# A change to a kernel

A Trainium2 kernel in Tile. Each change is traced through the code before it is run; then its result is given, and at the end why.

## The inputs

From the reference program:

~~~python
kernel_name = 'mk_adj_preln_d4_adj_64_70db6f'
~~~

The reference program's inputs, by name, type and shape:

~~~text
x: float32 [4096, 64]
adj: float32 [4096, 4096]
L0_gnn_intent_embeds: float32 [4096, 32]
L0_gnn_W_sp: float32 [6, 64, 32]
L0_gnn_a_sp: float32 [6, 64]
L0_gnn_W_int: float32 [2, 64, 32]
L0_gnn_a_int: float32 [2, 64]
L0_gnn_W_out: float32 [256, 64]
L0_gnn_a_out: float32 [128]
L1_gnn_r: float32 [1]
L1_gnn_w_att: float32 [128, 1]
L1_gnn_b_att: float32 [1]
L2_gnn_W: float32 [128, 64]
L2_gnn_b: float32 [64]
L3_gnn_weight: float32 [64, 64]
L3_gnn_bias: float32 [64]
~~~

## The kernel

This version passes the check below. Parts that the changes do not touch are left out, as marked.

~~~python
import math
from itertools import zip_longest
from contextlib import ExitStack, contextmanager
import concourse.bass as bass
import concourse.tile as tile
from concourse import bass_isa, mybir
from concourse.masks import make_identity
from concourse._compat import with_exitstack
F32 = mybir.dt.float32
BF16 = mybir.dt.bfloat16
F16 = mybir.dt.float16
F8 = mybir.dt.float8e4
# ... lines 13 to 22 left out
P = 128
# ... lines 24 to 26 left out
G = 512
# ... lines 28 to 54 left out
NS = HW // G
# ... lines 56 to 89 left out
):
# ... lines 91 to 99 left out
    cpool = ctx.enter_context(tc.tile_pool(name="const", bufs=1))
# ... lines 101 to 103 left out
    ident = cpool.tile([P, P], F32, name="ident")
    make_identity(nc, ident)
# ... lines 106 to 146 left out
    def transpose_to(dst, src, cols, pool, engine_copy):
        ps = pool.tile([P, G], F32, name="tr", tag="misc")
        for b, s in enumerate(src):
            nc.tensor.transpose(ps[:cols, b * P : (b + 1) * P], s, ident)
        engine_copy(dst, ps[:cols, : len(src) * P])
    def row_of(cols, pool):
        ps = pool.tile([P, G], F32, name="row", tag="misc")
        for b in range(GB):
            dg = spool.tile([P, P], F32, name="diag", tag="diag")
            nc.vector.tensor_scalar(dg, ident, cols[:, b : b + 1], None, ALU.mult)
# ... lines 157 to 160 left out
    def by_node(acc, width, pool, ps_pool):
        st = pool.tile([width, G], F32, name="sums", tag="sums", bufs=2)
        nc.scalar.copy(st, acc)
        ps = ps_pool.tile([P, GB, width], F32, name="sumsT", tag="misc")
        for b in range(GB):
            nc.tensor.transpose(ps[:, b, :], st[:, b * P : (b + 1) * P], ident[:width, :width])
# ... lines 167 to 218 left out
    with ExitStack() as l0:
# ... lines 220 to 240 left out
        with ExitStack() as ha:
            hp = ha.enter_context(tc.tile_pool(name="heads", bufs=1))
            work = ha.enter_context(tc.tile_pool(name="hwork", bufs=2))
            ps_acc = ha.enter_context(tc.tile_pool(name="ps_acc", bufs=6, space=PSUM))
# ... lines 245 to 293 left out
            pss = ps.tile([P, HO], F32, name="pss", tag="misc")
# ... lines 295 to 299 left out
            for b in range(NB):
                pw = ps.tile([P, HO + 2 * NH], F32, name="pwh", tag="misc")
# ... lines 302 to 324 left out
            for g in range(NG):
                wrow = work.tile([P, NH, G], F32, name="wrow", tag="wrow")
                for hd in range(NH):
                    pr = ps.tile([P, G], F32, name="prow", tag="misc")
# ... lines 329 to 355 left out
                for b in range(GB):
                    pt = ps.tile([P, NH // 2, P], F32, name="pairsT", tag="misc")
                    for k in range(NH // 2):
                        nc.tensor.transpose(
                            pt[:, k, :], pairs[:, k, b * P : (b + 1) * P], ident
                        )
                    nc.vector.tensor_copy(
                        na[:, b],
                        pt.rearrange("p k (s w) -> p (k s) w", s=2)[:, :, 0:O1],
# ... lines 365 to 371 left out
                for b in range(GB):
# ... lines 373 to 380 left out
                    pw = ps.tile([P, D + 2], F32, name="pwho", tag="misc")
# ... lines 382 to 393 left out
        with ExitStack() as oa:
            hp = oa.enter_context(tc.tile_pool(name="outatt", bufs=1))
            work = oa.enter_context(tc.tile_pool(name="owork", bufs=2))
            ps_acc = oa.enter_context(tc.tile_pool(name="ps_oacc", bufs=2, space=PSUM))
# ... lines 398 to 402 left out
            pss = ps.tile([P, D], F32, name="psso", tag="misc")
# ... lines 404 to 427 left out
    with ExitStack() as l1:
# ... lines 429 to 431 left out
        ps_acc = l1.enter_context(tc.tile_pool(name="ps_vacc", bufs=2, space=PSUM))
        ps_dist = l1.enter_context(tc.tile_pool(name="ps_dist", bufs=2, space=PSUM))
        ps = l1.enter_context(tc.tile_pool(name="ps_l1", bufs=2, space=PSUM))
# ... lines 435 to 520 left out
        with tc.issue_after(last_ln.ins):
            both = nc.scalar.preload_act_table_set("natural_log_exp_and_others")
        with tc.issue_after(both.ins):
# ... lines 524 to 616 left out
    with ExitStack() as l2:
        lp = l2.enter_context(tc.tile_pool(name="l2", bufs=1))
        work = l2.enter_context(tc.tile_pool(name="l2work", bufs=2))
        ps_acc = l2.enter_context(tc.tile_pool(name="ps_nacc", bufs=2, space=PSUM))
        ps = l2.enter_context(tc.tile_pool(name="ps_l2", bufs=3, space=PSUM))
# ... lines 622 to 628 left out
        for g in range(NG):
# ... lines 630 to 648 left out
            pz = ps.tile([P, GB, D], F32, name="pz", tag="misc")
# ... lines 650 to 669 left out
    with ExitStack() as l3:
        lp = l3.enter_context(tc.tile_pool(name="l3", bufs=1))
        work = l3.enter_context(tc.tile_pool(name="l3work", bufs=3))
        ps_acc = l3.enter_context(tc.tile_pool(name="ps_sacc", bufs=2, space=PSUM))
        ps = l3.enter_context(tc.tile_pool(name="ps_l3", bufs=2, space=PSUM))
# ... lines 675 to 689 left out
        after = lp.tile([P, P], BF16, name="after")
        nc.vector.scalar_tensor_tensor(after, ident, -BIG, aft, ALU.mult, ALU.add)
# ... lines 692 to 696 left out
        for g in range(NG):
# ... lines 698 to 701 left out
            pz = ps.tile([P, GB, D], F32, name="psup", tag="misc")
# ... lines 703 to 774 left out
):
# ... lines 776 to 787 left out
    cpool = ctx.enter_context(tc.tile_pool(name="const", bufs=1))
# ... lines 789 to 791 left out
    ident = cpool.tile([P, P], F32, name="ident")
    make_identity(nc, ident)
# ... lines 794 to 865 left out
    def inverse_root(name, v, pool):
# ... lines 867 to 870 left out
        for _ in range(3):
# ... lines 872 to 905 left out
    def layernorm_relu(pool=None, tag="wide"):
        with ExitStack() as ln:
            wide = pool or ln.enter_context(tc.tile_pool(name="ln", bufs=2))
            for bs in halves:
                for _ in norm_steps(bs, wide, tag, act=pool is None):
                    pass
    def transpose_to(dst, src, cols, pool, engine_copy):
        ps = pool.tile([P, G], F32, name="tr", tag="misc")
        for b, s in enumerate(src):
            nc.tensor.transpose(ps[:cols, b * P : (b + 1) * P], s, ident)
        engine_copy(dst, ps[:cols, : len(src) * P])
    def row_of(cols, pool):
        ps = pool.tile([P, G], F32, name="row", tag="misc")
        for b in range(GB):
            dg = spool.tile([P, P], F32, name="diag", tag="diag")
            nc.vector.tensor_scalar(dg, ident, cols[:, b : b + 1], None, ALU.mult)
# ... lines 922 to 925 left out
    def by_node(acc, width, pool, ps_pool):
        st = pool.tile([width, G], F32, name="sums", tag="sums", bufs=2)
        nc.scalar.copy(st, acc)
        ps = ps_pool.tile([P, GB, width], F32, name="sumsT", tag="misc")
        for b in range(GB):
            nc.tensor.transpose(ps[:, b, :], st[:, b * P : (b + 1) * P], ident[:width, :width])
# ... lines 932 to 940 left out
    whop = ctx.enter_context(tc.tile_pool(name="whop", bufs=1))
    who = whop.tile([P, NB, D + 2], F32, name="who")
    with ExitStack() as l0:
# ... lines 944 to 1012 left out
        mask_d = [
            [dram.tile([P, JT, HW], U8, name=f"edges{q}_{hf}") for hf in range(2)]
# ... lines 1015 to 1017 left out
        noedge_d = [
            [dram.tile([P, JT, HW], U8, name=f"noedge{q}_{hf}") for hf in range(2)]
# ... lines 1020 to 1022 left out
        mres = [mpool.tile([P, JT, HW], U8, name="mres", tag="mres") for _ in range(NQ)]
# ... lines 1024 to 1028 left out
        def transfers_after(src, *pairs):
            ins = nc.gpsimd.tensor_copy(tick.bitcast(src.dtype)[:, 0 : src.shape[1]], src)
            with tc.issue_after(ins.ins):
# ... lines 1032 to 1052 left out
        def behind(*marks):
            with ExitStack() as e:
                for i in marks:
                    e.enter_context(tc.issue_after(i))
                yield
# ... lines 1058 to 1063 left out
        def split_edges(pool, srow, negs, edges, n, step=DVE_STEP, others=True, bufs=2):
# ... lines 1065 to 1084 left out
            done_at[:] = [i.ins for i in at[-2:]]
# ... lines 1086 to 1092 left out
        idq = ident.rearrange("p (q c h) -> p q c h", q=4, c=4)
# ... lines 1094 to 1099 left out
        meanq = lp.tile([P, NH, 2, O], F16, name="meanq")
# ... lines 1101 to 1103 left out
        YC_d = dram.tile([NH, P, NB * 2 * O], F16, name="YC_d")
        orow_d = [dram.tile([1, HW], F32, name="orow_d") for _ in halves]
# ... lines 1106 to 1113 left out
        def value_tiles():
            return (
                vpool.tile([P, 4, NB, O], BF16, name="ybh", tag="ybh"),
                vpool.tile([P, NB, 2 * O], F16, name="ych", tag="ych"),
# ... lines 1118 to 1122 left out
        def value_part(hd, yb, yc, bs, src, s, pz):
# ... lines 1124 to 1133 left out
            hi, lo = (
                yc[:, bs, c * O : (c + 1) * O] if s else yb[:, c, bs].bitcast(F16) for c in range(2)
# ... lines 1136 to 1157 left out
        with ExitStack() as pa:
# ... lines 1159 to 1166 left out
            pm = ps.tile([P, HO], F32, name="pmh", tag="misc")
# ... lines 1168 to 1197 left out
            nc.vector.tensor_reduce(
                rows, ident.rearrange("p (q c) -> p q c", q=NS)[:, :, 0], AX.X, ALU.add
# ... lines 1200 to 1204 left out
            with in_order():
                nc.vector.tensor_reduce(fsum, FT[0:F, :], AX.X, ALU.add)
                for g in range(HW // G):
                    pr = (ps, ps2)[g % 2].tile([P, G], F32, name="psr", tag="misc")
# ... lines 1209 to 1212 left out
                for b0 in range(0, NB, 8):
                    pw = (ps, ps2)[b0 // 8 % 2].tile([P, 8, KZ], F32, name="pst", tag="misc")
# ... lines 1215 to 1250 left out
                pzs = [work.tile([P, NB // 2, O], F32, name="pz", tag="pz") for _ in halves]
                fss = [work.tile([P, NB, NH], F32, name="fs", tag="fs") for _ in range(2)]
# ... lines 1253 to 1262 left out
                valued = denominators(0, now[0]).ins
# ... lines 1264 to 1280 left out
        with ExitStack() as ha:
# ... lines 1282 to 1285 left out
            ps_acc = ha.enter_context(tc.tile_pool(name="ps_acc", bufs=1, space=PSUM))
            def row_scores(work, ps):
                sr = x_flat[:, 0 : 2 * G].rearrange("p (k i) -> p k i", k=2)
                for k in range(2):
                    pr = ps.tile([P, G], F32, name="prs", tag="misc")
# ... lines 1291 to 1300 left out
                pss = ps.tile([P, HO], F32, name="pss", tag="misc")
# ... lines 1302 to 1319 left out
            def other_products(k):
# ... lines 1321 to 1323 left out
                for b in range(0, 4, 2):
                    pw = ps.tile([P, 2, NH - 1, O], F32, name="pwh", tag="misc")
# ... lines 1326 to 1342 left out
            def scores_row(i):
                pr = ps.tile([HB, P], F32, name="pro", tag="misc")
                nc.tensor.transpose(pr, who[:, halves[i], D], ident)
# ... lines 1346 to 1348 left out
            def extremes(i, bs):
                t, v = who[:, bs, D + 1], who[:, bs, 0:D]
# ... lines 1351 to 1357 left out
            for hf in range(2):
# ... lines 1359 to 1366 left out
                em4 = work.tile([P, G], F16, name="em4", tag="em4")
                for hd in range(NH):
# ... lines 1369 to 1399 left out
                    ycn = hp.tile([P, NB, 2 * O], F16, name="ycn", tag="ycn")
# ... lines 1401 to 1406 left out
                    accL, accD = (ps_acc.tile([P, G], F32, name=n, tag=n) for n in ("accL", "accD"))
                    parts = [(accB, yb[:, c]) for c in range(3)]
                    if spatial:
                        parts = [(a, yb[:, c].bitcast(F16)) for c, a in enumerate((accB, accL))]
                    parts.append((accD, yb[:, len(parts)]))
                    def add_up(acc, values, moving, start, stop):
                        for k in range(NS):
                            ins = nc.tensor.matmul(
# ... lines 1415 to 1420 left out
                        return ins.ins
                    def empty_rows():
# ... lines 1423 to 1425 left out
                        pf = ps.tile([P, GB, NS, NH], F32, name="pf", tag="misc")
# ... lines 1427 to 1444 left out
                    for j0 in range(0, NB, 2):
# ... lines 1446 to 1459 left out
                        else:
                            with behind(*((valued,) if hf == 0 and first else ())):
# ... lines 1462 to 1473 left out
                        def inside(of_b):
                            for i, j in enumerate(range(j0, j0 + 2)):
                                for n, (acc, y) in enumerate(parts):
                                    if (acc is accB) not in of_b:
                                        continue
                                    ins = add_up(
# ... lines 1480 to 1486 left out
                            return ins
                        if j0 == NB - 2:
                            inside([False])
                            sums = inside([True])
                        elif j0 == 0 and not first:
                            sums = inside([True])
                        else:
                            sums = inside([True, False])
                        for i, j in enumerate(range(j0, j0 + 2)):
                            for c in range(2):
                                cs = slice(c * O, (c + 1) * O)
                                add_up(
                                    accC,
                                    yc[:, j, cs],
                                    lambda k, i=i: C[:, i, k * G : (k + 1) * G],
                                    start=j == 0 and c == 0,
                                    stop=False,
                                )
                                if whole:
                                    add_up(
                                        accC,
                                        ycn[:, j, cs],
                                        lambda k, i=i: B[:, i, k * G : (k + 1) * G],
                                        start=False,
                                        stop=False,
                                    )
                        if first and j0 == 4:
                            dm = ps.tile([P, G], F32, name="dm", tag="misc")
                        if first and j0 >= 4:
                            with behind(sums):
                                for j in range(counted, min(counted + 3, NB)):
                                    add_up(
                                        dm,
                                        YD[:, j].rearrange("p c h -> p (c h)"),
                                        lambda k, j=j: mres[j // JT].bitcast(F8)[
                                            :, j % JT, k * G : (k + 1) * G
                                        ],
                                        start=(j == 0),
                                        stop=(j == NB - 1),
                                    )
                                    counted = j + 1
                        if first and j0 == NB - 6:
                            assert counted == NB
                            with behind(*done_at):
                                empty_rows()
                        if j0 == 0 and not first:
                            inside([False])
                        if hf == 0 and hd > 0 and j0 % (NB // 2) == 8 and later:
                            transfers_after(B.bitcast(U8)[0:1, 0, 0:4], *later.pop(0))
                        if hf == 0 and first and j0 == 8:
                            with behind(sums, *done_at):
                                row_scores(work, ps)
                        if hf == 0 and first and j0 // 2 < NB // 4:
                            with behind(sums, *done_at):
                                other_products(j0 // 2)
                        if hf == 0 and first and j0 == NB // 2:
                            load_products(zt, hd + 1)
                        if j0 >= (NB - 8 if first else NB // 2 - 4):
                            with behind(*done_at):
                                for _ in range(2 if first else 1):
                                    next(coming, None)
                        if j0 >= 2 and pending:
                            next(pending, None)
                        if hf == 1 and hd == 1 and j0 == NB // 2:
                            with behind(*done_at):
                                scores_row(0)
                                extremes(0, halves[0])
                    for c in range(2):
                        for k in range(NS):
                            nc.tensor.matmul(
                                accC[k * O : (k + 1) * O, :],
                                lhsT=meanq[k * O : (k + 1) * O, hd, c, :],
                                rhs=em4[k * O : (k + 1) * O, :],
                                start=False,
                                stop=c == 1,
                            )
                    ev = by_g
                    if spatial:
                        nc.vector.tensor_scalar(ev[:, 1, :], accL, 1.0 / LO, None, ALU.mult)
                    nc.vector.tensor_copy(ev[:, 0, :], accD)
                    if spatial:
                        nc.vector.tensor_tensor(ev[:, 1, :], ev[:, 1, :], accB, ALU.add)
# ... lines 1569 to 1574 stand in the diff
                        num = x.rearrange("p b d -> p (b d)").rearrange("p (b c) -> p b c", b=HB)
                        nm = work.tile([P, HB, O], F32, name="nm", tag="nm")
                        rd = work.tile([P, HB], F32, name="rd", tag="rd", bufs=2)
# ... lines 1578 to 1588 stand in the diff
                        nmg = nm.rearrange("p (k b) o -> p b k o", b=GB)
                        whg = grouped(wh)
                        pt, pt1 = by_block(0), by_block(1)
                        rd2 = work.tile([P, HB], F32, name="rd2", tag="rd2")
                        nc.vector.tensor_reduce(grouped(rd), pt[:, :, :, 0:3], AX.X, ALU.add)
                        nc.vector.tensor_reduce(grouped(rd2), pt[:, :, :, 3:6], AX.X, ALU.add)
                        nc.vector.tensor_tensor(
                            nmg, pt1, whg.unsqueeze(3).to_broadcast([P, GB, NS, O]), ALU.mult
# ... lines 1597 to 1602 stand in the diff
                        nc.vector.tensor_scalar(rd, rd, 1e-30, None, ALU.max)
                        nc.vector.reciprocal(rd, rd)
                        nc.vector.tensor_scalar(rd, rd, Mh[:, hd : hd + 1], None, ALU.mult)
                        nc.vector.tensor_tensor(nmg, nmg, pt, ALU.add)
                        yield
                        nc.vector.tensor_tensor(
                            nm, nm, rd.unsqueeze(2).to_broadcast([P, HB, O]), ALU.mult
                        )
                        ng = by_g[:, 3].rearrange("p (b o) -> p b o", o=O)
                        nc.scalar.activation(ng, nm, AF.Relu, scale=-1.0)
                        relieved = nc.scalar.activation(ng, ng, AF.Exp, scale=-1.0)
                        relieved_at[:] = [relieved.ins]
                        nc.vector.scalar_tensor_tensor(
                            num[:, :, (hd % 4) * O : (hd % 4 + 1) * O], ng, -1.0, nm, ALU.add, ALU.max
                        )
                        if hd % 4 < 3:
                            return
                        yield
                        c = hd // 4
                        def product(bq):
                            pw = ps.tile([P, GB, D + 2], F32, name="pwho", tag="misc")
                            for b in range(GB):
                                made = nc.tensor.matmul(
                                    pw[:, b, :],
                                    lhsT=by_g[:, 3 - bq % 2, b * P : (b + 1) * P],
                                    rhs=rho[:, c, :],
                                    start=True,
                                    stop=True,
                                )
                            last_product[:] = [made.ins]
                            ws = who[:, hf * HB + bq * GB : hf * HB + (bq + 1) * GB, :]
                            if c == 0:
                                nc.vector.tensor_copy(ws, pw)
                            else:
                                nc.vector.tensor_tensor(ws, ws, pw, ALU.add)
                        for bq in range(NS):
                            yield
                            transpose_to(
                                by_g[:, 3 - bq % 2],
                                [num[:, bq * GB + b, :] for b in range(GB)],
                                P,
                                ps,
                                nc.scalar.copy,
                            )
                            if bq:
                                product(bq - 1)
                        yield
                        if final:
                            extremes(1, slice(HB, NB - GB))
                        product(NS - 1)
                    pending = finish_unit()
            for _ in pending:
                pass
            with in_order():
                scores_row(1)
                extremes(2, slice(NB - GB, NB))
            at_end = (relieved_at[0], last_product[0])
        ea.close()
        load_x()
        l0.close()
        lq = ctx.enter_context(tc.tile_pool(name="l1", bufs=1))
        KX = 8
        KA = D + KX
        def scalar_tile(name):
            return lq.tile([P, 1], F32, name=name)
        rt, rabs, sqc, cc = (scalar_tile(n) for n in ("rt", "rabs", "sqc", "cc"))
        nc.gpsimd.dma_start(rt, r_in.unsqueeze(0).to_broadcast([P, 1]))
        c2, m2c, p2c, s2c, cneg, maxn, hrow = (
            scalar_tile(n) for n in ("c2", "m2c", "p2c", "s2c", "cneg", "maxn", "hrow")
        )
        def radii():
            nc.vector.scalar_tensor_tensor(rabs, rt, -1.0, rt, ALU.mult, ALU.max)
            nc.vector.reciprocal(sqc, rabs)
            nc.vector.tensor_tensor(cc, rt, rt, ALU.mult)
            nc.vector.reciprocal(cc, cc)
            nc.vector.tensor_tensor(c2, cc, cc, ALU.mult)
            nc.vector.tensor_scalar(m2c, cc, -2.0, None, ALU.mult)
            nc.vector.tensor_scalar(s2c, sqc, math.sqrt(2.0) * DIST_S, None, ALU.mult)
            nc.vector.tensor_scalar(p2c, cc, 2.0, None, ALU.mult)
            nc.vector.tensor_scalar(cneg, cc, -1.0, None, ALU.mult)
            nc.vector.tensor_scalar(maxn, rabs, 1.0 - PROJ_EPS, None, ALU.mult)
            nc.vector.tensor_scalar(hrow, rabs, 0.5, None, ALU.mult)
            nc.vector.tensor_copy(ident16, ident)
# ... lines 1686 to 1695 left out
        XQ = who[:, :, 0:D1]
        XA_all, LD_all = (lq.tile([P, N], F32, name=n) for n in ("XAf", "LDf"))
        XC, XH, LC, LH = (
            t.bitcast(F16)[0:rows, i * N : (i + 1) * N]
# ... lines 1700 to 1703 left out
        ident16 = lq.tile([P, P], F16, name="ident16")
        MOV = lq.tile([P, N], BF16, name="MOV")
        last_log = []
        def layer1_nodes(bs, work, aug, last=False):
# ... lines 1708 to 1738 left out
            last_log[:] = [nc.scalar.activation(lb, zn, AF.Ln, bias=one_t, scale=-1.0).ins]
# ... lines 1740 to 1745 left out
            e16 = work.tile([P, n, 2, 2], F16, name="e16", tag="e16", bufs=1)
# ... lines 1747 to 1783 left out
        def layer1_sides(bs, bank, aug):
            for b0 in range(bs.start, bs.stop, OB):
                sides = (XC, C_XL, P), (LC, C_XH, P), (XH, C_XH2, KA), (LH, C_XH3, KA)
                for dst, c, cols in sides:
                    pt = bank()
                    for b in range(OB):
                        nc.tensor.transpose(
                            pt[:cols, b * P : (b + 1) * P], aug[:, b0 + b, c : c + cols], ident16
                        )
                    yield dst[:, b0 * P : (b0 + OB) * P], pt[:cols]
        def layer1_scores(bs, ps):
            n = bs.stop - bs.start
            parts = lq.tile([P, 3, n], F32, name="parts")
            p16 = lq.tile([P, 3, n], BF16, name="p16")
            tmp = lq.tile([P, n], F32, name="ptmp")
            lr_d = dram.tile([3, n * P], BF16, name="lr_d")
            nc.vector.tensor_copy(tmp, left[:, bs])
            for c in range(3):
                nc.vector.tensor_copy(p16[:, c], tmp)
                if c < 2:
                    nc.vector.tensor_tensor(tmp, tmp, p16[:, c], ALU.subtract)
            nc.vector.tensor_copy(parts, p16)
            pt = ps.tile([3 * n, P], F32, name="ppt", tag="misc")
            nc.tensor.transpose(pt, parts.rearrange("p c b -> p (c b)"), ident)
            rows = lq.tile([3 * n, P], BF16, name="prows")
            nc.vector.tensor_copy(rows, pt)
            nc.sync.dma_start(lr_d.rearrange("c (b p) -> (c b) p", b=n), rows)
            for r in range(0, 2 * O, O):
                nc.sync.dma_start(MOV[r : r + 3, bs.start * P : bs.stop * P], lr_d)
        HO2 = N // 4
        NK = HO2 // G
        OB = HO2 // P
        el = ctx.enter_context(ExitStack())
        wlast = el.enter_context(tc.tile_pool(name="wlast", bufs=2, side="right"))
        with ExitStack() as ob:
            hp = ob.enter_context(tc.tile_pool(name="outatt", bufs=1))
            work = ob.enter_context(tc.tile_pool(name="owork", bufs=2))
            ps_acc = ob.enter_context(tc.tile_pool(name="ps_oacc", bufs=6, space=PSUM))
            ps = ob.enter_context(tc.tile_pool(name="ps_omisc", bufs=2, space=PSUM))
            vals = who[:, :, 0:D]
            tcol = who[:, :, D + 1]
            nto = hp.tile([P, NB], F32, name="nto")
            wno = hp.tile([P, NB], F32, name="wno")
            td = hp.tile([P, NB], F32, name="td")
            fz = hp.tile([P, 2, NB], F32, name="fzo")
            Qo = hp.tile([P, 1], F32, name="Qo")
            srow = hp.tile([P, N], F32, name="srowo")
            YB = hp.tile([P, NB, 2, D], F16, name="YBo")
            YC = hp.tile([P, NB, 2, D], F16, name="YCo")
            YD1 = hp.tile([P, NB, O], BF16, name="YD1")
            YD2 = hp.tile([P, NB, O], BF16, name="YD2")
            nc.gpsimd.memset(YD1, 0.0)
            nc.gpsimd.memset(YD2, 0.0)
            YCn = hp.tile([P, NB // 8, 2, 2 * D], F16, name="YCn")
            negated = []
            aug = hp.tile([P, NB, C_EL + KX], F16, name="aug")
            meano = hp.tile([P, NK, 2, D], F16, name="meano")
            fold_1 = hp.tile([P, D], F32, name="fold_1")
            nc.vector.tensor_tensor(fold_1, ident[:, 0:D], ident[:, D:], ALU.add)
            fold_3 = hp.tile([P, D], F32, name="fold_3")
            nc.vector.scalar_tensor_tensor(
                fold_3, ident[:, D:], 1.0 / LO, ident[:, 0:D], ALU.mult, ALU.add
            )
            fold_4 = hp.tile([P, 3, NK], F32, name="fold_4")
            idq = ident.rearrange("p (q c) -> p q c", q=4)
            for i in range(2):
                nc.vector.tensor_reduce(
                    fold_4[:, i], idq[:, 0:NK, 3 * i : 3 * i + 3], AX.X, ALU.add
                )
            nc.vector.tensor_reduce(fold_4[:, 2], idq[:, NK:, 0:3], AX.X, ALU.add)
            m3 = spool.tile([P, 4], F32, name="m3")
            for u in range(4):
                us = slice(u % 2 * HO2, (u % 2 + 1) * HO2)
                nc.sync.dma_start(
                    srow[:, u * HO2 : (u + 1) * HO2],
                    orow_d[u // 2][:, us].to_broadcast([P, HO2]),
                )
            for bs in halves:
                nc.vector.tensor_scalar(nto[:, bs], tcol[:, bs], -1.0, None, ALU.mult)
            psv = ps.tile([P, 8, D], F32, name="psv", tag="misc")
            with behind(at_end[1]):
                for g in range(4):
                    nc.tensor.matmul(
                        psv,
                        lhsT=ones,
                        rhs=vals[:, g * 8 : (g + 1) * 8],
                        start=(g == 0),
                        stop=(g == 3),
                    )
# ... lines 1873 to 1878 stand in the diff
                nc.scalar.activation(fz[:, 1], td, AF.Exp, scale=ALPHA)
                nc.vector.tensor_tensor(Mo, m3[:, 2:3], m3[:, 3:4], ALU.max)
                nc.vector.tensor_scalar(Mo, Mo, 1e-30, None, ALU.max)
                nc.vector.reciprocal(Qo, Mo)
                nc.vector.tensor_scalar(Qo, Qo, VAL, None, ALU.mult)
                def parts(bs, i):
                    n = bs.stop - bs.start
                    fq = work.tile([P, NB // 4], F32, name="fq", tag="fq")[:, 0:n]
                    nc.vector.tensor_scalar(fq, fz[:, i, bs], Qo, None, ALU.mult)
                    pz = work.tile([P, NB // 4, D], F32, name="pzo", tag="pzo")[:, 0:n]
                    nc.vector.tensor_tensor(pz, vals[:, bs], over(fq, D), ALU.mult)
                    yield 1
                    y = (YB, YC)[i]
                    nc.scalar.copy(y[:, bs, 0], pz)
                    yield 1
                    nc.vector.tensor_tensor(y[:, bs, 1] if i else pz, pz, y[:, bs, 0], ALU.subtract)
                    yield 1
                    if i == 0:
                        nc.scalar.activation(y[:, bs, 1], pz, AF.Copy, scale=LO)
                        yield 1
                    elif bs.stop % 8 == 0:
                        b = bs.stop - 6
                        negated.append(
                            nc.vector.tensor_scalar(
                                YCn[:, b // 8],
                                YC[:, b : b + 2].rearrange("p i s d -> p i (s d)"),
                                -1.0,
                                None,
                                ALU.mult,
                            )
                        )
                def factors(i):
                    fs = work.tile([P, NB], F32, name="fso", tag="fso")
                    nc.vector.tensor_scalar(fs, fz[:, i], VAL, None, ALU.mult)
                    yield 1
                    p3 = [YD1[:, :, 3 * i + c] for c in range(3)]
                    for c in range(2):
                        nc.scalar.copy(p3[c], fs)
                        yield 1
                        nc.vector.tensor_tensor(fs if c == 0 else p3[2], fs, p3[c], ALU.subtract)
                        yield 1
                staggered(parts(slice(0, 2), 0), parts(slice(0, 2), 1))
                staggered(parts(slice(2, 8), 0), parts(slice(2, 8), 1), factors(0), factors(1))
                nc.vector.tensor_copy(YD2[:, :, 0:3], YD1[:, :, 3:6])
                for b in range(8, NB, 8):
                    staggered(*(parts(slice(b, b + 8), i) for i in range(2)))
                nc.vector.tensor_scalar(
                    wno, who[:, :, D], m3[:, 0:1], EXP_CAP, ALU.add, ALU.min
                )
                nc.scalar.activation(wno, wno, AF.Exp, scale=1.0 - ALPHA)
                wsum = spool.tile([P, D], F32, name="wsum")
                nc.vector.tensor_reduce(wsum, psv.rearrange("p b d -> p d b"), AX.X, ALU.add)
                mean = hp.tile([P, NK, D], F32, name="omean")
                nc.vector.tensor_scalar(mean[:, 0], wsum, Qo, 1.0 / N, ALU.mult, ALU.mult)
                for k in reversed(range(NK)):
                    r = (NK + k) * O
                    nc.vector.tensor_scalar(
                        mean[:, k], mean[:, 0], ident[:, r : r + 1], None, ALU.mult
                    )
                nc.scalar.copy(meano[:, :, 0, :], mean)
                nc.vector.tensor_tensor(
                    meano[:, :, 1, :], mean, meano[:, :, 0, :], ALU.subtract
                )
                sp = spool.tile([P, 1], F32, name="spo")
                nc.vector.tensor_tensor(sp, m3[:, 0:1], m3[:, 1:2], ALU.add)
                nc.vector.tensor_scalar(bad[:, 4 * NB + 1 : 4 * NB + 2], sp, SPREAD, None, ALU.is_gt)
            with tc.issue_after(negated[-1].ins):
                radii()
            def finish_unit(u, evs, between=lambda: None):
                evD, evB, evC = evs[0], evs[1 : 1 + NK], evs[1 + NK :]
                w2 = wno[:, u * OB : (u + 1) * OB].rearrange("p (k b) -> p b k", k=NK)
                pd = ps.tile([P, GB, 3, NK], F32, name="pdo", tag="misc")
                for b in range(GB):
                    nc.tensor.matmul(
                        pd[:, b].rearrange("p i k -> p (i k)"),
                        lhsT=evD[:, b * P : (b + 1) * P],
                        rhs=fold_4.rearrange("p i k -> p (i k)"),
                        start=True,
                        stop=True,
                    )
# ... lines 1959 to 1969 left out
                moved = []
                for k in range(NK):
                    nm = work.tile([P, GB, D], F32, name="nmo", tag="nmo")
                    for ev, fold, first in ((evB[k], fold_3, True), (evC[k], fold_1, False)):
                        pn = ps.tile([P, GB, D], F32, name="pno", tag="misc")
                        for b in range(GB):
                            nc.tensor.matmul(
                                pn[:, b, :],
                                lhsT=ev[:, b * P : (b + 1) * P],
# ... lines 1979 to 1989 left out
                    moved.append(nm)
                for k, nm in enumerate(moved):
# ... lines 1992 to 1995 left out
            for u in range(4):
                us = slice(u * HO2, (u + 1) * HO2)
                hs = slice((u % 2) * HO2, (u % 2 + 1) * HO2)
                accB, accC = (
                    [ps_acc.tile([P, G], F32, name="acco", tag="acc") for _ in range(NK)]
                    for _ in range(2)
                )
                dd = ps_acc.tile([P, G], F32, name="ddo", tag="acc")
                for q in range(NQ):
# ... lines 2005 to 2007 left out
                    for t in range(0, JT, 2):
# ... lines 2009 to 2011 left out
                        with behind(*(at_end[:1] if u == 0 and j0 < 4 else ())):
# ... lines 2013 to 2023 left out
                        if t:
                            with behind(*done_at):
# ... lines 2026 to 2030 left out
                            if u == 1 and j0 == 2:
                                with behind(kept.ins):
# ... lines 2033 to 2048 left out
                    with behind(sums.ins):
# ... lines 2050 to 2070 left out
                    elif u:
                        for _ in range(2):
                            next(beside, None)
                assert not u or next(beside, None) is None
                if u == 3:
                    layer1_scores(slice(0, NB - OB), ps)
                    with behind(*last_log):
# ... lines 2078 to 2080 left out
                em = work.tile([P, G], F16, name="emo", tag="emo", bufs=1)
                nc.vector.tensor_scalar(em, evD, 0.0, None, ALU.is_equal)
                evs = [evD]
                for k in range(NK):
                    ev = work.tile([P, G], F32, name="evB", tag="evB", bufs=NK)
                    (nc.vector.tensor_copy if k else nc.scalar.copy)(ev, accB[k])
                    evs.append(ev)
                for k in range(NK):
# ... lines 2089 to 2095 left out
                    ev = work.tile([P, G], F32, name="evC", tag="evC", bufs=NK)
                    (nc.vector.tensor_copy if k else nc.scalar.copy)(ev, accC[k])
                    evs.append(ev)
                pending = (u, evs)
            side = lambda: ps_acc.tile([P, OB * P], F16, name="trd", tag="acc")
            asked = []
            coming = layer1_sides(slice(0, NB - OB), side, aug)
            def ask(n=1):
                for _ in range(n):
# ... lines 2105 to 2107 left out
            with in_order():
# ... lines 2109 to 2135 left out
                for _ in chain:
# ... lines 2137 to 2169 left out
    def pairs_fast(es, VT, nodes, scales):
# ... lines 2171 to 2175 left out
        nc.vector.tensor_scalar(noid, ident, -2.0 * LMAX - 200.0, None, ALU.mult)
# ... lines 2177 to 2186 left out
        first, final = ({row[k] for row in rows} for k in (0, -1))
        ends, beside, seen = [], [True], set()
        edges, sig, far, accs, squares = {}, {}, {}, {}, {}
        with ExitStack() as ss:
# ... lines 2191 to 2256 left out
            def turn(gi, gj, t0):
                F_, v = far[gi, gj], sig[gi, gj]
                for t in range(t0, t0 + 2):
                    pf = ps_f.tile([P, G], F32, name="pf", tag="pf")
                    for b in range(GB):
                        nc.tensor.transpose(
                            pf[:, b * P : (b + 1) * P], F_[:, b, t * P : (t + 1) * P], ident
# ... lines 2264 to 2272 left out
            def sums(gi, gj, t0):
                begin, end = (gi, gj) in first, (gi, gj) in final
# ... lines 2275 to 2289 left out
            def last_column(gi, gj, t0):
                acci, accj, w = accs[gi], accs["j"], sig[gj, gi]
                begin, end = (gi, gj) in first, (gi, gj) in final
# ... lines 2293 to 2306 left out
            def bring(gi, gj):
# ... lines 2308 to 2313 left out
                if (gi, gj) in final:
# ... lines 2315 to 2325 left out
            def check_edges(n):
                for _ in range(n):
# ... lines 2328 to 2376 left out
    def finish_steps(bs, VQ, VT, fold_v, pabs, f, f2, kp, pf, ac2, wide, bank, beside):
# ... lines 2378 to 2383 left out
        for g in range(bs.start // GB, bs.stop // GB):
            pt = bank()[:, 0 : GB * D1].rearrange("p (b d) -> p b d", d=D1)
            for b in range(GB):
                c = (g * GB + b) * P
                nc.tensor.matmul(
                    pt[:, b, :], lhsT=VT[:, c : c + P], rhs=fold_v, start=True, stop=True
                )
            gs = slice(g * GB, (g + 1) * GB)
            nc.vector.tensor_tensor(VQ[:, gs, :], pt, over(pabs[:, gs], D1), ALU.mult)
# ... lines 2393 to 2474 left out
    def layers_fast(es, wide, nodes, ends, parts, ready, VT):
        HO2 = N // 4
        NK = HO2 // G
        HH, SS = parts
        cp = es.enter_context(tc.tile_pool(name="lconst", bufs=1))
        ids = ident.rearrange("p (q c) -> p q c", q=4)
# ... lines 2481 to 2485 left out
        nc.vector.scalar_tensor_tensor(
            fold_h, ident[:, D:], 1.0 / LO, ident[:, 0:D], ALU.mult, ALU.add
        )
        cnt16 = cp.tile([P, G], BF16, name="cnt16")
        ps = es.enter_context(tc.tile_pool(name="ps_l23", bufs=2, space=PSUM))
# ... lines 2491 to 2519 left out
        ends.append(nodes(0, lambda: ps.tile([P, G], F32, name="pvt", tag="misc"), [False]))
        with in_order():
            for quarter, after in zip(ends, ends[1:] + [iter(())]):
                most = 12
                for wait in quarter:
                    for _ in range(min(1, most) if wait else 0):
                        next(after, None)
                        most -= 1
        def not_before_nodes():
            return tc.issue_after(ready[-1].ins)
        with not_before_nodes():
# ... lines 2531 to 2541 left out
            nc.vector.scalar_tensor_tensor(
                tri, ident, MAX_NEIGH * VBITS, aft, ALU.mult, ALU.add
# ... lines 2544 to 2548 left out
            pm3 = ps.tile([P, D], F32, name="pm3", tag="misc")
# ... lines 2550 to 2571 left out
        def layer2_group(b0, part, deg):
            bs = slice(b0, b0 + GB)
            pz = ps.tile([P, GB, 2 * D], F32, name="pz", tag="misc")
# ... lines 2575 to 2610 left out
            pu = ps.tile([P, GB, D], F32, name="psup", tag="misc")
# ... lines 2612 to 2624 left out
        def in_turn(one, other):
            for n, _ in enumerate(zip_longest(one, other)):
                if n % 2 and len(todo) + len(ahead) > CHECKS_3:
                    with tc.issue_after((valued or ready)[-1].ins):
# ... lines 2629 to 2636 left out
        ps_acc = es.enter_context(tc.tile_pool(name="ps_sacc", bufs=2, space=PSUM))
# ... lines 2638 to 2643 left out
        accs = [rank_bank("nacc") for _ in range(NS)]
# ... lines 2645 to 2714 left out
        ev = [work.tile([P, G], F32, name="ev2", tag="ev2", bufs=NS) for _ in range(NS)]
        for k in range(NS):
            (nc.vector.tensor_copy if k % 2 else nc.scalar.copy)(ev[k], accs[k])
        pl = ps.tile([P, G], F32, name="plate", tag="misc")
        nc.tensor.matmul(pl, lhsT=lat, rhs=cnt16, start=True, stop=True)
        rank_rows(pl, 0)
        pd = ps.tile([P, GB, NS], F32, name="pdeg", tag="misc")
# ... lines 2722 to 2728 left out
        in_turn_all(*(layer2_group(g * GB, ev[g], deg[:, g, :]) for g in range(NS)))
        def segment(k):
# ... lines 2731 to 2749 left out
            ev = work.tile([P, G], F32, name="ev2", tag="ev2", bufs=NS)
            nc.scalar.copy(ev, acc)
            pd = ps.tile([P, GB], F32, name="pdeg1", tag="misc")
# ... lines 2753 to 2763 left out
            return layer2_group(HB + k * GB, ev, deg)
        in_turn(segment(0), segment(1))
        chains = zip_longest(segment(2), segment(3))
        def later_ranks():
            pl = ps.tile([P, G], F32, name="plate1", tag="misc")
# ... lines 2769 to 2779 left out
        def ranks(u, j0):
            pvs = {ik: rank_bank("pv") for ik in both[:-1]}
            pvs[both[-1]] = ps.tile([P, G], F32, name="pv", tag="misc") if u else rank_bank("pv")
# ... lines 2783 to 2809 left out
        def add_up(u, j0, w):
            if j0 == 0:
                accs[u] = [sum_bank("sacc") for _ in range(NK)]
# ... lines 2813 to 2823 left out
            ev = work.tile([P, NK, G], F32, name="ev3", tag="ev3")
            for k, acc in enumerate(accs.pop(u)):
                (nc.vector.tensor_copy if k else nc.scalar.copy)(ev[:, k, :], acc)
            return u, ev
        def bring(u, ev):
            for k in range(NK):
                b0 = (u * NK + k) * GB
                pn = ps.tile([P, GB, D], F32, name="pn3", tag="misc")
                for b in range(GB):
                    nc.tensor.matmul(
                        pn[:, b, :],
                        lhsT=ev[:, k, b * P : (b + 1) * P],
# ... lines 2836 to 2872 left out
    with ExitStack() as es:
# ... lines 2874 to 2880 left out
        def scales():
            nc.vector.tensor_copy(fold_v[:, 0:D], ident[:, 0:D])
            nc.vector.tensor_tensor(
                fold_v[:, D:], ident[:, D + 31 : D + 32], ident[:, P - 1 :], ALU.add
# ... lines 2885 to 2893 left out
        HH, SS = (
            t.rearrange("p (b s d) -> p b s d", s=2, d=D)
            for t in (XA_all.bitcast(F16)[:, 0:N], XA_all.bitcast(F16)[:, N:])
# ... lines 2897 to 2970 left out
~~~

## The check

Each version is built for the chip and then run in the instruction-level simulator with its race detector on. The run must end, and the outputs must be finite and agree with the reference within bounds. A version can fail by a data race, a semaphore race, a deadlock, NaN or inf, wrong values, a read of memory that it has not written, or a refusal by the build. The simulator fills memory that was never written with NaN and refuses most reads of bytes that still belong to an earlier tile. Tile gives a tile its slot at its first write; tiles of one tag take their slots in the order in which the code first writes them, while other ready work may be reordered; a deadlock over slots is found when the kernel is built.

## Change 1, to the kernel above

~~~diff
--- before.py
+++ after.py
@@ -1569,6 +1569,8 @@
                     else:
                         nc.scalar.copy(ev[:, 1, :], accB)
                     nc.scalar.copy(ev[:, 2, :], accC)
+                    moved, idle = [], accL
+                    lines = ident.bitcast(F16)
                     def finish_unit(hf=hf, hd=hd, ev=ev, fme=fme):
                         final = hf == 1 and hd == NH - 1
                         wh = wn[:, hf * HB : (hf + 1) * HB, hd]
@@ -1578,11 +1580,13 @@
                         def by_block(s):
                             pt = ps.tile([P, GB, NS, O], F32, name="pt", tag="misc")
                             for b in range(GB):
-                                nc.tensor.transpose(
-                                    pt[:, b].rearrange("p k o -> p (k o)"),
-                                    ev[:, s, b * P : (b + 1) * P],
-                                    ident,
-                                )
+                                moved[:] = [
+                                    nc.tensor.transpose(
+                                        pt[:, b].rearrange("p k o -> p (k o)"),
+                                        ev[:, s, b * P : (b + 1) * P],
+                                        ident,
+                                    ).ins
+                                ]
                             return pt
                         def grouped(t):
                             return t.rearrange("p (k b) -> p b k", b=GB)
@@ -1597,6 +1601,15 @@
                         )
                         yield
                         pt = by_block(2)
+                        if final:
+                            with behind(moved[0]):
+                                for _ in range(32):
+                                    nc.tensor.matmul(
+                                        idle[:, 0 : 2 * P],
+                                        lhsT=lines[:, 0:P],
+                                        rhs=lines,
+                                        start=True, stop=True
+                                    )
                         nc.vector.tensor_tensor(rd, rd, wh, ALU.mult)
                         nc.vector.tensor_tensor(rd, rd, rd2, ALU.subtract)
                         nc.vector.tensor_tensor(rd, rd, fme[:, hd], ALU.add)
@@ -1873,6 +1886,12 @@
             with in_order():
                 nc.vector.tensor_reduce(m3, mx.rearrange("p i c -> p c i"), AX.X, ALU.max)
                 m3 = col_maxs(m3, 4, "omax", hp)
+                spare = ps.tile([P, G], F32, name="spare", tag="misc")
+                lines = ident.bitcast(F16)
+                for _ in range(32):
+                    nc.tensor.matmul(
+                        spare[:, 0 : 2 * P], lhsT=lines[:, 0:P], rhs=lines, start=True, stop=True
+                    )
                 Mo = hp.tile([P, 1], F32, name="Mo")
                 nc.vector.tensor_scalar(td, tcol, m3[:, 0:1], None, ALU.subtract)
                 nc.scalar.activation(fz[:, 0], td, AF.Exp)
~~~

### Trace

1. The diff, hunk by hunk.
 - Hunk 1 (in the head loop of the two-half pass, after the evacuations of accB, accC, accD, accL): adds `moved, idle = [], accL` and `lines = ident.bitcast(F16)`. It touches the PSUM tile accL, tag "accL" in `ps_acc` (bufs=1), and the constant `ident`.
 - Hunk 2 (`by_block`): wraps each transpose so that `moved[:]` holds the `.ins` of the latest one. Operands are unchanged.
 - Hunk 3 (`finish_unit`, after `pt = by_block(2)`): if `final`, 32 matmuls write `idle[:, 0:256]`, behind `moved[0]`.
 - Hunk 4 (start of the output attention): allocates `spare`, tag "misc" in pool `ps` (ps_omisc, bufs=2); 32 matmuls write `spare[:, 0:256]`. Nothing reads it.

2. Shapes and legality of the operands. `ident` is `cpool.tile([P, P], F32)`, 128 x 128 fp32, 512 bytes a partition. `bitcast(F16)` gives 128 x 256 fp16. `lhsT=lines[:, 0:P]` is 128 x 128 and `rhs=lines` is 128 x 256. The output is 128 x 256 fp32, 1024 bytes, inside one 2 KiB bank. Both operands are 2-byte floats of one dtype, and the output is fp32 as TensorE requires. `ident` has been written by `make_identity(nc, ident)`, and the same bytes are read through the bitcast. The name `lines` is a local; hunk 4 redefines it with the same value. Other uses of a name `lines` cannot be seen in the omitted lines.

3. Do the values produce NaN or inf? fp32 1.0 is 0x3F800000. As little-endian halves the low one is 0x0000 = 0.0 and the high one is 0x3F80. In fp16, 0x3F80 has exponent 01111 and mantissa 0x380, so it is 1.875. Zeros remain zeros. Products are at most 1.875 squared, about 3.52, with one contribution per row. All are finite, whatever becomes of them.

4. Which object is `idle` at the time of the matmuls? `moved, idle = [], accL` runs in the enclosing function for each unit, and `finish_unit` is a generator closing over `idle` and `moved` late: its defaults are only `hf, hd, ev, fme`. `pending = finish_unit()` is advanced during the next unit's j0 loop. By then, could `idle` be rebound? The rebind sits after the next unit's evacuation, so during that loop `idle` still names the old unit's accL. But the matmuls run only for `final`, that is hf == 1 and hd == NH - 1, the last unit. It is drained by `for _ in pending: pass` after all loops. So `idle` is the last unit's accL, and `moved` its list. Is `moved` unbound or empty when `moved[0]` is read? `by_block(0)`, `by_block(1)` and `by_block(2)` have each filled it with one element, the last transpose of GB. So `moved[0]` is the last transpose of `by_block(2)`. `behind` hands each mark to `tc.issue_after`, which takes an instruction; other calls pass `.ins` likewise.

5. Is accL still a live tile then? It was allocated by `accL, accD = (ps_acc.tile([P, G], F32, name=n, tag=n) for n in ("accL", "accD"))` per unit, one slot per tag. For the last unit there is no later tile of tag "accL". The release follows all accessors, and the new matmuls are accessors. Does the drain happen inside the `with` of `ps_acc`? `ps_acc` is entered on `ha`; the drain loop `for _ in pending` is printed at the indentation of `for hf in range(2)`, inside `with ExitStack() as ha:`. The pool is therefore open.

6. accL when `spatial` is false. In that branch `parts = [(accB, yb[:, c]) for c in range(3)]` and nothing accumulates into accL; the evacuation is `else: nc.scalar.copy(ev[:, 1, :], accB)`. The tile would be first written by the new matmuls, or in the spatial case by the `inside` matmuls. What sets `spatial` is in an omitted line. A tile that gets its slot at the first write would, in the non-spatial case, be placed when the idle matmuls write it. accL's tag is its own with one buffer. If earlier units were spatial, their accL tiles were read by `nc.vector.tensor_scalar(ev[:, 1, :], accL, ...)` in program order long before the drain, and they release normally. No cycle arises either way.

7. Order of the new writes against the readers of accL. In the spatial case VectorE reads accL into `ev[:, 1, :]`. The idle matmuls overwrite accL, a WAR that Tile tracks through the tile's access history, so TensorE waits for VectorE's read. Is there a loop in that wait? The matmuls are behind `moved[0]`, a transpose reading `ev[:, 2]`, while `by_block(1)` has already read `ev[:, 1]`, which depends on that VectorE read. So the dependence was met earlier. `ev[:, 1]` also gets accB added through `tensor_tensor`, before the generator. No cycle.

8. Does the write damage another group? `start=True` clears the has_written bits over the whole 2 KiB bank on the quadrants written, by the Trainium skill's page on PSUM. accL is [P, 512] fp32, exactly one bank, so no other tile shares it. The last unit's accL group, if it has one, has been closed and read. `spare`, [P, G] fp32, also fills its own bank. Each of the 32 matmuls has `start=True, stop=True`, so each overwrites; 32 same-address writes on one engine stay in queue order, and the same page says matmuls complete in program order. They use the full 128 x 128 array, so there are no different row tiles.

9. Does a write without a reader leave a bank collision? After `ha` closes, the pools' banks go to `ps_oacc` (6) and `ps_omisc` (2), 8 banks in all. A new tile over accL's bank must wait for the release of accL, which now depends on the idle matmuls. TensorE writes are followed by TensorE writes or by VectorE readers of later tiles, with Tile's dependences between them. The output pass's matmuls come later in the same TensorE queue, unless reordered by the scheduler; `behind(at_end[1])` and `at_end[:1]` already tie the first of them to the end of the last unit. The release waits make the order sound.

10. Could early work of the output pass need accL's bank before the idle matmuls issue, and the idle matmuls wait on that work? The idle matmuls depend on transposes and on the old `ev` only, nothing of the output pass. One direction only.

11. Hunk 4: slots of "misc" in `ps_omisc`, bufs=2. Order of tag "misc": `psv` is allocated and first written by the 4 matmuls under `behind(at_end[1])`, then perhaps a tile inside `col_maxs(m3, 4, "omax", hp)`, then `spare`, then finish_unit's tiles `pd`, `pn` and so on. `psv` is read only later: `nc.vector.tensor_reduce(wsum, psv...)`, still inside the `with in_order()` block, after all of the parts. So `psv` holds one slot until then. What pool does `col_maxs` use? Its printed call passes `hp`, an SBUF pool, as the last argument; its body is omitted. If it takes a PSUM tile from `ps`, that would be read within it to give m3 and be released. Then `spare` takes the second slot, with `psv` in the first. Does anything between `spare` and the `wsum` reduction allocate a third "misc"? The printed lines from `Mo` through `spo` show `hp`, `work` and `spool` tiles only. `spare` has no reader and is released after its own last matmul. So the next "misc" tile, `pd` or `layer1_scores`' `ppt`, finds a slot.

12. `in_order()` and the engines. Its body is omitted, but the block already holds instructions of several engines. Does `spare`'s write wait on something later in order? Its slot waits on `col_maxs`' tile, if any, whose readers precede it in program order. The TensorE instructions wait on nothing from VectorE that comes after them. If `in_order` chains instructions, it does so in program order, which closes no loop.

13. Is a never-read tile refused? A tile with writers but no readers still has accessors, so a release can be generated. The Trainium skill states no rule about unread results, and the printed code offers none to compare, so a small doubt remains.

14. Reading `ident` through a bitcast while others read it: only reads occur, and `ident` is in the `const` pool with bufs=1, written once. `radii` reads it into ident16, another read. The `bitcast` of a tile is used elsewhere, as in `XA_all.bitcast(F16)[:, 0:N]`, giving a doubled free size. fp32 transposes using `ident` as the moving or stationary operand are unaffected.

15. `moved` also has a clash to check: the name `moved = []` inside the output attention's `finish_unit(u, ...)` is a local of that function, so it does not touch the outer list. In the earlier generator `moved[:] =` is a slice assignment, needing no nonlocal. The `finish_unit` of the heads is exhausted before the redefinition.

16. Weighing. The additions are warm-up matmuls whose results are discarded. The riskiest new access is the late write of accL; in the spatial case it is closed by the order of `nc.vector.tensor_scalar(ev[:, 1, :], accL, ...)` before it, and in either case by accL having a whole bank, and by the drain lying inside `ha`. The second is the "misc" slot for `spare` while `psv` is held; it closes since two slots suffice on the printed lines. The forecast is a pass, with remaining doubt over the hidden `col_maxs` and `in_order`.

Verdict before the run: it passes the check (chance of passing: 85 in 100).

### Result

The version passed the check. It also gave the right result on a Trainium2 chip.

## Why change 1 passed

A near version produced NaN or inf:

~~~text
NonfiniteError: who_93 has 1005 nan elements, 1.53350830078125%
~~~

From that version to this one:

~~~diff
--- before.py
+++ after.py
@@ -1571,5 +1571,5 @@
                     nc.scalar.copy(ev[:, 2, :], accC)
                     moved, idle = [], accL
-                    lines = who.rearrange("p b d -> p (b d)").bitcast(F16)[:, 0:G]
+                    lines = ident.bitcast(F16)
                     def finish_unit(hf=hf, hd=hd, ev=ev, fme=fme):
                         final = hf == 1 and hd == NH - 1
@@ -1604,7 +1604,10 @@
                         if final:
                             with behind(moved[0]):
-                                for _ in range(16):
+                                for _ in range(32):
                                     nc.tensor.matmul(
-                                        idle, lhsT=lines[:, 0:P], rhs=lines, start=True, stop=True
+                                        idle[:, 0 : 2 * P],
+                                        lhsT=lines[:, 0:P],
+                                        rhs=lines,
+                                        start=True, stop=True
                                     )
                         nc.vector.tensor_tensor(rd, rd, wh, ALU.mult)
@@ -1885,7 +1888,9 @@
                 m3 = col_maxs(m3, 4, "omax", hp)
                 spare = ps.tile([P, G], F32, name="spare", tag="misc")
-                lines = who.rearrange("p b d -> p (b d)").bitcast(F16)[:, 0:G]
-                for _ in range(16):
-                    nc.tensor.matmul(spare, lhsT=lines[:, 0:P], rhs=lines, start=True, stop=True)
+                lines = ident.bitcast(F16)
+                for _ in range(32):
+                    nc.tensor.matmul(
+                        spare[:, 0 : 2 * P], lhsT=lines[:, 0:P], rhs=lines, start=True, stop=True
+                    )
                 Mo = hp.tile([P, 1], F32, name="Mo")
                 nc.vector.tensor_scalar(td, tcol, m3[:, 0:1], None, ALU.subtract)
~~~

The easiest place to break was the operand of the discarded matmuls: a bitcast turns fp32 halves into fp16 numbers. `lines = ident.bitcast(F16)` keeps it right. An fp32 0.0 gives two zeros; 1.0 is 0x3F800000, giving 0.0 and 0x3F80 = 1.875. Every operand is finite, and each product is at most 3.515625.

The near version took `lines` from `who`, computed fp32 data. A low half whose five exponent bits are all ones and whose mantissa is nonzero is an fp16 NaN. The message's share fits: 1005 of 65536 is exactly 1.53350830078125%, and 65536 is 128 x 512, the shape of `[:, 0:G]`. About 1 in 32 arbitrary low halves, half of all elements, gives 1.56%. The message names `who_93`, so the deciding rule, that NaN in an operand is refused even though nothing reads the product, comes from the message. Which of the two sites was met first is not shown.

The writes are safe too. `accL` is [P, G] fp32, a whole 2 KiB bank, so `start=True` clears no other tile's bits. In the spatial case its reader `nc.vector.tensor_scalar(ev[:, 1, :], accL, 1.0 / LO, None, ALU.mult)` comes earlier in the code, and Tile tracks that dependence; otherwise these matmuls are its first write, and the earlier units' tiles of the tag are released before it (step 6). `spare` takes the second "misc" slot beside `psv`.

The trace in hindsight. The forecast was right. Step 3 decided it: it worked out the fp16 values hidden in `ident` and found them finite, which is exactly where the near version fails. Steps 5 to 8 close the late write to `accL`, and step 11 closes the slots on the printed lines. One detail of step 9 is false: `at_end[:1]` holds `relieved`, a ScalarE activation, and `issue_after` holds back only instructions of its mark's own engine, so it ties no matmul; only `behind(at_end[1])`, whose mark is a matmul, does. The release waits that step 9 also names still make the order sound. Step 11 rested on the left-out body of `col_maxs`, step 12 on that of `in_order`, and step 6 on the unseen setting of `spatial`. The pass settles, for the check, step 13's doubt over a PSUM tile that is written and never read, and the doubts over those bodies as they affect this build.

To carry over. When filler matmuls read a live tile through a bitcast, work out what its bit patterns mean in the new dtype: the check here reported NaN in an operand although the product was discarded. Then check that the filler's output tile has no later reader.
